# A change to a kernel

A Trainium2 kernel in Tile for eight cores. Each change is traced through the code before it is run; then its result is given, and at the end why.

## The inputs

From the reference program:

~~~python
kernel_name = 'mk_perceiver_d1_seqx_r2_4ba89f'
~~~

The reference program's inputs, by name, type and shape, before any split over the cores:

~~~text
x: bfloat16 [2, 512, 512]
ctx_1024: bfloat16 [2, 8192, 512]
L0_attn_Wq: bfloat16 [512, 512]
L0_attn_Wkv: bfloat16 [512, 128]
L0_attn_Wo: bfloat16 [512, 512]
L0_attn_norm_w: bfloat16 [512]
L0_attn_norm_b: bfloat16 [512]
L0_attn_out_norm_w: bfloat16 [512]
L0_attn_out_norm_b: bfloat16 [512]
L0_ffn_router_w: bfloat16 [8, 512]
L0_ffn_w_gate: bfloat16 [8, 1024, 512]
L0_ffn_w_up: bfloat16 [8, 1024, 512]
L0_ffn_w_down: bfloat16 [8, 512, 1024]
~~~

## The kernel

This version passes the check below.

~~~python
from contextlib import ExitStack
import concourse.bass as bass
from concourse import mybir
F32 = mybir.dt.float32
F16 = mybir.dt.float16
BF16 = mybir.dt.bfloat16
U32 = mybir.dt.uint32
ACT = mybir.ActivationFunctionType
ALU = mybir.AluOpType
AX = mybir.AxisListType
GROUPS = [list(range(8))]
EPS = 1e-5
NF = 8
WAIT = {"PE": 0, "DVE": 0, "ACT": 0, "POOL": 0, "SP": 0.0}
class View:
    def __init__(self, tile, region=None, n=0, chain=()):
        self.tile, self.region, self.n, self.chain = tile, region, n, chain
    def __getitem__(self, idx):
        if self.region is not None:
            return View(self.tile, self.region, self.n, self.chain + (("__getitem__", (idx,), {}),))
        idx = idx if isinstance(idx, tuple) else (idx,)
        region, n = [], 1
        for d, size in enumerate(self.tile.shape):
            i = idx[d] if d < len(idx) else slice(None)
            r = range(size)[i] if isinstance(i, slice) else range(i, i + 1)
            region.append((r[0], r[-1] + 1))
            if d:
                n *= len(r)
        return View(self.tile, region, n, (("__getitem__", (idx,), {}),))
    def __getattr__(self, name):
        if name.startswith("__"):
            raise AttributeError(name)
        def call(*a, **k):
            n = self.n
            if name == "broadcast_to":
                n = 1
                for v in a[0][1:]:
                    n *= v
            return View(self.tile, self.region, n, self.chain + ((name, a, k),))
        return call
    def real(self):
        v = self.tile.get()
        for name, a, k in self.chain:
            v = getattr(v, name)(*a, **k)
        return v
class LazyTile:
    def __init__(self, pool, shape, dtype, name, bufs, tag):
        self.pool, self.shape, self.dtype, self.name, self.bufs, self.tag = pool, list(shape), dtype, name, bufs, tag
        self.handle, self.log, self.ops = None, [], []
    def get(self):
        if self.handle is None:
            kw = {} if self.bufs is None else {"bufs": self.bufs}
            self.handle = self.pool.pool.tile(self.shape, self.dtype, name=self.name, **kw)
        return self.handle
class LazyPool:
    def __init__(self, prog, pool, bufs, psum=False):
        self.prog, self.pool, self.bufs, self.psum, self.tags = prog, pool, bufs, psum, {}
    def tile(self, shape, dtype, name, bufs=None):
        t = LazyTile(self, shape, dtype, name, bufs, self.tags.setdefault(name, []))
        t.line = t.tag
        if self.psum and name in ("r", "m"):
            t.line = self.tags.setdefault((name, self.prog.lane), [])
            t.line.append(t)
        t.limit = bufs or self.bufs
        t.tag.append(t)
        return View(t)
class Op:
    def __init__(self, eng, fn, dur, group, after=0.0):
        self.eng, self.fn, self.dur, self.group, self.after = eng, fn, dur, group, after
        self.preds, self.tiles, self.alts = {}, [], [(eng, fn, dur, None)]
def is16(v):
    return v.tile.dtype in (BF16, F16) and not v.tile.pool.psum
class Prog:
    def __init__(self):
        self.ops, self.group, self.lane = [], 0, 0
    def add(self, eng, fn, dur, reads, writes, after=0.0):
        op = Op(eng, fn, dur, self.group, after)
        i = len(self.ops)
        for v, w in [(v, False) for v in reads] + [(v, True) for v in writes]:
            t = v.tile
            region = None if t.pool.psum else v.region
            for region2, w2, j in t.log:
                if (w or w2) and j != i and (region is None or all(a < d and c < b for (a, b), (c, d) in zip(region, region2))):
                    op.preds[j] = max(op.preds.get(j, 0.0), 1.0 if w and not w2 and self.ops[j].after else 0.0)
            t.log.append((region, w, i))
            if not t.ops or t.ops[-1] != i:
                t.ops.append(i)
            if t not in op.tiles:
                op.tiles.append(t)
        self.ops.append(op)
        return op
    def order(self):
        ops = self.ops
        succ = [[] for _ in ops]
        for i, op in enumerate(ops):
            for j in op.preds:
                succ[j].append(i)
        path = [0.0] * len(ops)
        for i in range(len(ops) - 1, -1, -1):
            path[i] = ops[i].dur + ops[i].after + max([path[k] + 0.15 for k in succ[i]], default=0.0)
        key = [(op.group, -path[i], i) for i, op in enumerate(ops)]
        left = [len(op.preds) for op in ops]
        ready_at = [0.0] * len(ops)
        pend = {e: set() for e in ("PE", "DVE", "ACT", "POOL", "SP")}
        for i, op in enumerate(ops):
            if not left[i]:
                for alt in op.alts:
                    pend[alt[0]].add(i)
        free = dict.fromkeys(pend, 9.0)
        free["SP"] = 9.8
        done, start, table = 0, [None] * len(ops), None
        opened, live, seen, fin = {}, {}, {}, {}
        sp_next = [i for i, op in enumerate(ops) if op.eng == "SP"][::-1]
        while done < len(ops):
            best = None
            for e, cand in pend.items():
                picks = []
                for i in cand:
                    op = ops[i]
                    if e == "SP" and i != sp_next[-1]:
                        continue
                    t0 = max(ready_at[i], free[e])
                    ok = True
                    for t in op.tiles:
                        if t.handle is None and id(t) not in opened:
                            tag = id(t.tag)
                            if t.line[seen.get(id(t.line), 0)] is not t or len(live.setdefault(tag, set())) >= t.limit:
                                ok = False
                                break
                            t0 = max(t0, fin.get(tag, 0.0))
                    if not ok:
                        continue
                    if e == "ACT" and op.alts[0][3] not in (None, table):
                        t0 += 1.28
                    if len(op.alts) > 1:
                        ends = {n: max(t0 if n == e else ready_at[i], free[n]) + d for n, _, d, _ in op.alts}
                        if min(ends, key=ends.get) != e:
                            continue
                    picks.append((t0, key[i], i, e))
                if not picks:
                    continue
                pick = min(picks)
                end = pick[0] + next(alt[2] for alt in ops[pick[2]].alts if alt[0] == e)
                soon = [p for p in picks if p[1] < pick[1] and p[0] - pick[0] < WAIT[e] * (end - p[0])]
                if soon:
                    pick = min(soon, key=lambda p: p[1])
                if best is None or pick[0] < best[0]:
                    best = pick
            t0, _, i, e = best
            op = ops[i]
            op.eng, op.fn, op.dur, op_table = next(alt for alt in op.alts if alt[0] == e)
            for t in op.tiles:
                if id(t) not in opened:
                    tag = id(t.tag)
                    opened[id(t)] = True
                    seen[id(t.line)] = seen.get(id(t.line), 0) + 1
                    live.setdefault(tag, set()).add(id(t))
            dur = op.dur
            table = op_table or table
            start[i] = t0
            free[op.eng] = t0 + dur
            end = t0 + dur
            for alt in op.alts:
                pend[alt[0]].discard(i)
            if op.eng == "SP":
                sp_next.pop()
            for k in succ[i]:
                o = ops[k]
                lat = op.after or (0.0 if op.eng == o.eng == "PE" else 0.13 if op.eng == o.eng else 0.18)
                if o.preds[i]:
                    lat = o.preds[i]
                ready_at[k] = max(ready_at[k], end + lat)
                left[k] -= 1
                if not left[k]:
                    for alt in o.alts:
                        pend[alt[0]].add(k)
            for t in op.tiles:
                t.count = getattr(t, "count", len(t.ops)) - 1
                if t.count == 0:
                    tag = id(t.tag)
                    live[tag].discard(id(t))
                    fin[tag] = max(fin.get(tag, 0.0), end + 0.18)
            done += 1
        self.start = start
        return sorted(range(len(ops)), key=lambda i: (start[i], i))
    def issue(self):
        for i in self.order():
            self.ops[i].fn()
def views(x):
    return [v for v in x if isinstance(v, View)]
def real(x):
    return x.real() if isinstance(x, View) else x
class Engine:
    def __init__(self, prog, name, eng):
        self.prog, self.name, self.eng = prog, name, eng
    def plan(self, m, *a, **k):
        outs = views([a[0]] if a else []) + views([k[x] for x in ("out", "accum_out") if x in k])
        ins_ = views(a[1:]) + views([v for n, v in k.items() if n not in ("out", "accum_out")])
        n, table = outs[0].n, None
        if self.name == "PE":
            dur = max(0.035, max(n, 1) * 0.00051)
        elif self.name == "DVE":
            if m in ("tensor_reduce", "bn_stats", "max", "max_index"):
                n = max(v.n for v in ins_)
            fast = all(is16(v) for v in outs + [v for v in ins_ if v.n > 1])
            if m in ("tensor_copy", "tensor_scalar"):
                rate = 0.25 if fast else 0.5 if all(v.tile.dtype in (BF16, F16) for v in outs + ins_) else 1.0
            elif m == "tensor_tensor":
                rate = 0.5 if fast else 1.0
            else:
                rate = 1.0
            dur = 0.07 + n * 0.00104 * rate + (0.06 if m == "scalar_tensor_tensor" else 0.0)
            if m == "tensor_scalar" and ins_[0].tile.pool.psum:
                dur += 0.07
        elif self.name == "ACT":
            dur = 0.045 + n * 0.0009 + (0.09 if "accum_out" in k else 0.0)
            if m == "activation":
                f = k["func"]
                if not isinstance(k.get("scale", 1.0), float) and n < 128:
                    dur = 0.29
                table = "gelu" if f == ACT.Gelu_apprx_tanh else "exp" if f in (ACT.Exp, ACT.Tanh) else None
        elif k.get("op") == ALU.pow:
            dur = 0.35 + 0.16 * n
        else:
            dur = 0.03 + n * (0.0009 if m == "memset" else 0.0021)
        eng = self.eng
        def fn():
            getattr(eng, m)(*[real(x) for x in a], **{n_: real(v) for n_, v in k.items()})
        return (self.name, fn, dur, table), ins_, outs
    def __getattr__(self, m):
        if m.startswith("__"):
            raise AttributeError(m)
        return lambda *a, **k: either(self.prog, self.plan(m, *a, **k))
def either(prog, *plans):
    op = prog.add(*plans[0][0][:1], None, 0.0, *plans[0][1:])
    op.alts = [p[0] for p in plans]
    op.dur = min(p[0][2] for p in plans)
    return op
def input_shard_spec():
    al = ("core_a", "core_b", "hbm")
    return {
        "ctx_1024": (None, al, None),
        "L0_ffn_w_gate": (None, al, None),
        "L0_ffn_w_up": (None, al, None),
        "L0_ffn_w_down": (None, None, al),
    }
def kernel(tc, ins, outs):
    nc = tc.nc
    x, ctx = ins["x"], ins["ctx_1024"]
    out = outs[0]
    prog = Prog()
    pe, dve, act, pool = (Engine(prog, n, e) for n, e in
                          (("PE", nc.tensor), ("DVE", nc.vector), ("ACT", nc.scalar), ("POOL", nc.gpsimd)))
    with (
        tc.sbuf_pool(name="cst", bufs=1) as cst_,
        tc.sbuf_pool(name="wk", bufs=2) as wk_,
        tc.sbuf_pool(name="sm", bufs=2) as sm_,
        tc.psum_pool(name="ps", bufs=1) as ps_,
    ):
        cst, wk, sm = LazyPool(prog, cst_, 1), LazyPool(prog, wk_, 2), LazyPool(prog, sm_, 2)
        ps = LazyPool(prog, ps_, 1, psum=True)
        def copy(out, in_):
            either(prog, act.plan("copy", out=out, in_=in_), dve.plan("tensor_copy", out=out, in_=in_))
        def sbuf_tt(**k):
            either(prog, dve.plan("tensor_tensor", **k), pool.plan("tensor_tensor", **k))
        def load(out, in_, us, transpose=False, late=1.3):
            f = nc.sync.dma_start_transpose if transpose else nc.sync.dma_start
            return prog.add("SP", lambda: f(out=real(out), in_=real(in_)), us, [], [out], after=late)
        crossed = []
        def send(dst, src, sem, us, **how):
            def fn():
                c = cc[0]
                inc = c.remote_dma_broadcast_einops(dst.real(), src.real(), remote_sem=S[sem], **how)
                c.wait_inc(S[sem], inc, acquire=[dst.real()])
            op = prog.add("POOL", fn, 0.06, [src], [dst], after=us + (2.0 if sem < 4 else 1.1))
            op.preds[opened[0]] = 0.0
            return op
        def send_all(parts, sem, us):
            def fn():
                c = cc[0]
                inc = sum(c.remote_dma_broadcast_einops(d.real(), v.real(), remote_sem=S[sem], **how) for d, v, how in parts)
                c.wait_inc(S[sem], inc, acquire=[d.real() for d, _, _ in parts])
            op = prog.add("POOL", fn, 0.1, [v for _, v, _ in parts], [d for d, _, _ in parts], after=us + 1.1)
            op.preds[opened[0]] = 0.0
        def G():
            return ps.tile([128, 512], F32, name="g", bufs=3)
        def PO():
            return ps.tile([128, 512], F32, name="po", bufs=2)
        def RT(shape=(128, 512), dt=F32):
            return ps.tile(list(shape), dt, name="r", bufs=2)
        def MT(shape=(128, 512), dt=F32):
            return ps.tile(list(shape), dt, name="m", bufs=1)
        xn = [cst.tile([128, 4, 512], BF16, name=f"xn{b}") for b in range(2)]
        cn = [[cst.tile([128, 4, 512], BF16, name=f"cn{b}{c}") for c in range(2)] for b in range(2)]
        ctxT = [[cst.tile([128, 4, 512], BF16, name=f"ctxT{c}" if b == 0 else f"ctxT1{c}") for c in range(2)] for b in range(2)]
        for k in range(4):
            load(xn[0][:, k, :], x[0, k * 128:(k + 1) * 128, :], 0.39)
        xs = cst.tile([128, 512], BF16, name="xs")
        transposes = []
        pid = []
        def load_own(b):
            def fn():
                if not pid:
                    pid.append(nc.sync.partition_id())
                nc.sync.dma_start(out=xs[0:64].real(), in_=x[b, bass.ds(pid[0] * 64, 64), :])
            prog.add("SP", fn, 0.4, [], [xs[0:64]], after=1.5)
        def load_ctxT(b, c):
            transposes.append(load(ctxT[b][c][:], ctx[b, c * 512:(c + 1) * 512, :], 1.87, True))
        def load_cn(b, c):
            load(cn[b][c][:], ctx[b, c * 512:(c + 1) * 512, :].rearrange("(k p) d -> p k d", p=128), 1.57)
        for c in range(2):
            load_ctxT(0, c)
            load_cn(0, c)
        load(xn[1][:], x[1].rearrange("(k p) d -> p k d", p=128), 1.57)
        xT = [cst.tile([128, 4, 512], BF16, name="xT", bufs=2) for b in range(2)]
        transposes.append(load(xT[1][:], x[1], 1.87, True))
        load_ctxT(1, 0)
        load_ctxT(1, 1)
        wgT = cst.tile([128, 4, 1024], BF16, name="wgT")
        wuT = cst.tile([128, 4, 1024], BF16, name="wuT")
        for t, n, c in ((wgT, "gate", 0), (wgT, "gate", 1), (wuT, "up", 0)):
            w_ = ins["L0_ffn_w_" + n][c * 4:(c + 1) * 4].rearrange("e f d -> (e f) d")
            transposes.append(load(t[:, :, c * 512:(c + 1) * 512], w_, 1.87, True))
        warm = cst.tile([128, 512], BF16, name="warm")
        dve.memset(warm[:], 0.0)
        idb = cst.tile([128, 128], BF16, name="idb")
        idf = cst.tile([128, 128], F32, name="idf")
        for t in (idb, idf):
            pool.memset(t[:], 1.0)
            pool.affine_select(out=t[:], in_=t[:], compare_op=ALU.is_equal, fill=0.0, base=0,
                               pattern=[[-1, 128]], channel_multiplier=1)
        mhalf = cst.tile([128, 4], F32, name="mhalf")
        pool.memset(mhalf[:], -0.5)
        idh = cst.tile([128, 128], F16, name="idh")
        pool.tensor_copy(out=idh[:], in_=idf[:])
        onesh = cst.tile([128, 128], F16, name="onesh")
        pool.memset(onesh[:], 1.0)
        nw = cst.tile([128, 4], F32, name="nw")
        nb = cst.tile([128, 4], F32, name="nb")
        rwT = cst.tile([128, 4, 8], BF16, name="rwT")
        csr = cst.tile([128, 8], F32, name="csr")
        def warmup(n):
            t = G()
            for i in range(n):
                pe.matmul(t[:], warm[:, 0:128], warm[:], start=True, stop=True)
        def stats(src, eps1, mul, n):
            st = sm.tile([64, 6], F32, name="st" + n)
            dve.bn_stats(out=st[:], in_=src)
            mv = sm.tile([64, 2], F32, name="mv" + n)
            dve.bn_aggr(out=mv[:], in_=st[:])
            r = sm.tile([64, 1], F32, name="r" + n)
            dve.tensor_scalar(out=r[:], in0=mv[:, 1:2], scalar1=mul, scalar2=eps1, op0=ALU.mult, op1=ALU.add)
            pool.tensor_tensor(out=r[:], in0=r[:], in1=mhalf[0:64, 0:1], op=ALU.pow)
            return mv, r
        recv = [cst.tile([128, 4, 2, 512], BF16, name=f"recv{b}") for b in range(2)]
        kva = [cst.tile([68, 4, 8, 16], F16, name=f"kva{b}") for b in range(2)]
        vv = [cst.tile([128, 4, 64], F16, name=f"vv{b}") for b in range(2)]
        hsa = [cst.tile([128, 2, 8, 2, 64], BF16, name=f"hsa{b}") for b in range(2)]
        wba = [[recv[b][:, 2 * i:2 * i + 2].rearrange("p a h f -> p (a h f)").bitcast(F16)
                .rearrange("p (r e t) -> p r e t", r=8, e=4) for i in range(2)] for b in range(2)]
        CUT = [(0, 2), (2, 3), (3, 4)]
        yr = [[cst.tile([128, j1 - j0, 8, 64], BF16, name=f"yr{b}{i}") for i, (j0, j1) in enumerate(CUT)] for b in range(2)]
        def fsrc(b, i):
            p, a0, a1 = ((0, 0, 2), (64, 0, 1), (64, 1, 2))[i]
            return recv[b][p:p + 64, a0:a1].rearrange("p a h f -> p (a h f)").rearrange("p (r f) -> p r f", r=8)
        fa = [[fsrc(b, i) for i in range(3)] for b in range(2)]
        nmd = cst.tile([128, 4, 128], F16, name="nmd")
        pool.memset(nmd[:], 0.0)
        ones_col = cst.tile([128, 1], F16, name="ones_col")
        pool.memset(ones_col[:], 1.0)
        for b in range(2):
            pool.memset(kva[b][64:68], 1.0)
        shared = [t[:] for t in recv + vv + hsa + yr[0] + yr[1]] + [t[0:64] for t in kva]
        rbm = [cst.tile([128, 2, 512], F32, name=f"rbm{b}") for b in range(2)]
        def prep_x(b, k):
            tp = ps.tile([128, 4, 128], BF16, name="r" if k % 2 or b else "po", bufs=2)
            for j in range(4):
                pe.transpose(tp[:, j, :], xn[b][:, k, j * 128:(j + 1) * 128], idb[:])
            copy(out=xT[b][:, :, k * 128:(k + 1) * 128], in_=tp[:])
        class Rows:
            def __init__(self, b):
                self.b = b
                self.mv = cst.tile([128, 4, 2], F32, name=f"mv4{b}")
                self.rf = cst.tile([128, 2, 4], F32, name=f"rf{b}")
                self.hl = cst.tile([128, 2, 2, 4], F16, name=f"hl{b}")
            def stats(self, k):
                st = sm.tile([128, 6], F32, name=f"sta{k}", bufs=1)
                dve.bn_stats(out=st[:], in_=xn[self.b][:, k, :])
                dve.bn_aggr(out=self.mv[:, k, :], in_=st[:])
            def rstd(self, a, b):
                r = self.rf[:, 0, a:b]
                dve.tensor_scalar(out=r, in0=self.mv[:, a:b, 1], scalar1=EPS, scalar2=None, op0=ALU.add)
                pool.tensor_tensor(out=r, in0=r, in1=mhalf[:, a:b], op=ALU.pow)
            def split(self):
                dve.tensor_tensor(out=self.rf[:, 1, :], in0=self.mv[:, :, 0], in1=self.rf[:, 0, :], op=ALU.mult)
                dve.tensor_copy(out=self.hl[:, 0], in_=self.rf[:])
                dve.tensor_tensor(out=self.hl[:, 1], in0=self.rf[:], in1=self.hl[:, 0], op=ALU.subtract)
            def bc(self, s):
                pb = ps.tile([128, 512], F32, name="r", bufs=2)
                for k in range(4):
                    for i in range(2):
                        pe.matmul(pb[:, k * 128:(k + 1) * 128], self.hl[:, i, s, k:k + 1].broadcast_to((128, 128)), idh[:],
                                  start=(i == 0), stop=(i == 1))
                copy(out=rbm[self.b][:, s, :], in_=pb[:])
        cs = [cst.tile([128, NF], F32, name=f"cs{b}") for b in range(2)]
        def colsum(b, f):
            act.activation(out=warm[:], in_=cn[b][f // 4][:, f % 4, :], func=ACT.Copy, scale=-1.0, accum_out=cs[b][:, f:f + 1])
        def prep1():
            r1 = Rows(1)
            for k in range(4):
                r1.stats(k)
            r1.rstd(0, 4)
            yield 6
            r1.split()
            yield 1
            r1.bc(0)
            r1.bc(1)
            yield 1
            tp = RT((128, 2, 4), BF16)
            for i, nme in enumerate(("norm_w", "norm_b")):
                pe.transpose(tp[:, i, :], rows[nme][:], idb[:4, :4])
            dve.tensor_copy(out=nw[:], in_=tp[:, 0, :])
            dve.tensor_copy(out=nb[:], in_=tp[:, 1, :])
            yield 1
            tp = RT((128, 4, 8), BF16)
            for k in range(4):
                pe.transpose(tp[:, k, :], rw[:, k * 128:(k + 1) * 128], idb[:8, :8])
            dve.tensor_copy(out=rwT[:], in_=tp[:])
            yield 2
            pc = RT((128, 8))
            for k in range(4):
                pe.matmul(pc[:], onesh[:], rwT[:, k, :], start=(k == 0), stop=(k == 3))
            dve.tensor_copy(out=csr[:], in_=pc[:])
            yield 0
        def weight_transposes():
            n_ = 0
            for n in ("up", "down"):
                for e in range(4 if n == "up" else 0, 8):
                    tp = ps.tile([128, 4, 128], BF16, name="g", bufs=3)
                    src = wnat[n, e // 4]
                    for j in range(4):
                        pe.transpose(tp[:, j, :], src[:, e % 4, j * 128:(j + 1) * 128], idb[:])
                    if n == "down":
                        o = wdT[e // 4][:, e % 4, :].rearrange("p (f j) -> p j f", j=4)
                    else:
                        o = wuT[:, :, e * 128:(e + 1) * 128]
                    copy(out=o, in_=tp[:])
                    n_ += 1
                    if n_ % 2 == 0:
                        yield
        pgs, gelus = {}, []
        POOL_F = ()
        GROUP1 = {0: 0, 1: 3}
        def gemms(b, s0):
            hT = cst.tile([128, NF, 512], F16, name="hT", bufs=2)
            po = {}
            xs = {}
            def gemm2(k, f):
                if f == 0:
                    po[k] = PO() if b == 1 or k < 2 else MT() if k == 2 else RT()
                pe.matmul(po[k][:], hT[:, f].rearrange("p (m k) -> p k m", k=4)[:, k], cn[b][f // 4][:, f % 4, :],
                          start=(f == 0), stop=(f == NF - 1))
            def send_part(k):
                pt = wk.tile([128, 2, 512], BF16, name=f"pt{k}", bufs=1)
                copy(out=pt[:, 0], in_=po[k][:])
                dve.tensor_tensor(out=pt[:, 1], in0=po[k][:], in1=pt[:, 0], op=ALU.subtract)
                send(recv[b][:, k], pt[:], s0 + k, 0.73, rearrange="R (S p) h f -> S (R p) h f")
            def scale(f, pg):
                u = wk.tile([128, 512], F32, name="u", bufs=4)
                dve.tensor_tensor(out=u[:], in0=pg[:], in1=rbm[b][:, 0, :], op=ALU.mult)
                xs[f] = u
            def act_mul(f):
                xx = wk.tile([128, 512], F16, name="xx", bufs=4)
                g = wk.tile([128, 512], F16, name="g", bufs=4)
                kw = dict(out=xx[:], in0=rbm[b][:, 1, :], scalar=cs[b][:, f:f + 1], in1=xs.pop(f)[:], op0=ALU.mult, op1=ALU.add)
                if b == 1 and f in POOL_F:
                    mc = wk.tile([128, 512], F32, name="th", bufs=2)
                    act.activation(out=mc[:], in_=rbm[b][:, 1, :], func=ACT.Identity, scale=cs[b][:, f:f + 1])
                    pool.tensor_tensor(out=xx[:], in0=kw["in1"], in1=mc[:], op=ALU.add)
                else:
                    dve.scalar_tensor_tensor(**kw)
                act.activation(out=g[:], in_=xx[:], func=ACT.Gelu_apprx_tanh)
                gelus.append(len(prog.ops) - 1)
                sbuf_tt(out=hT[:, f, :], in0=g[:], in1=xx[:], op=ALU.mult)
            def gemm1(b, f):
                pg = G()
                for k in range(4):
                    pe.matmul(pg[:], ctxT[b][f // 4][:, k, (f % 4) * 128:(f % 4 + 1) * 128], xT[b][:, k, :],
                              start=(k == 0), stop=(k == 3))
                    if k == 1:
                        yield
                pgs[b, f] = pg
            LAG = 4
            NK = 4 if b == 0 else 2
            for f in range(NF):
                prog.group = GROUP1[b]
                if (b, f) not in pgs:
                    yield from gemm1(b, f)
                pg = pgs[b, f]
                colsum(b, f)
                scale(f, pg)
                act_mul(f)
                yield
                prog.group = (0, 3)[b]
                if f >= LAG:
                    for k in range(NK):
                        gemm2(k, f - LAG)
                        if k % 2:
                            yield
            prog.group = (0, 3)[b]
            if b == 0:
                rest = [(k, f) for f in (4, 5) for k in range(4)] + [(k, f) for k in range(4) for f in (6, 7)]
            else:
                rest = [(k, f) for f in range(NF - LAG, NF) for k in range(2)] + [(k, f) for k in range(2, 4) for f in range(NF)]
            for i, (k, f) in enumerate(rest):
                gemm2(k, f)
                if f == NF - 1:
                    send_part(k)
                if i % 2 == 1:
                    yield
        def wide(t, k):
            return t[:, k:k + 2].rearrange("p a t -> p (a t)")
        x2 = [cst.tile([64, 512], F32, name=f"x2{b}") for b in range(2)]
        z0 = cst.tile([128, 512], F16, name="z0")
        hs = cst.tile([128, 512], BF16, name="hs")
        dw = cst.tile([128, 8, 64], F16, name="dw")
        qTas = [cst.tile([68, 8, 64], F16, name=f"qTa{b}") for b in range(2)]
        zT = cst.tile([128, 5, 64], F16, name="zT")
        on = cst.tile([128, 5, 64], F16, name="on")
        oT = cst.tile([128, 5, 64], F16, name="oT")
        x2T = cst.tile([128, 9, 64], BF16, name="x2T")
        x2hl = cst.tile([128, 2, 512], BF16, name="x2hl")
        for t in (zT, on, oT, x2T):
            pool.memset(t[:, t.tile.shape[1] - 1, :], 0.0)
        for t in (z0, hs, dw, xs, x2hl, *qTas):
            pool.memset(t[64:t.tile.shape[0]], 0.0)
        def attention(b, s0):
            x1p = MT() if b == 0 else PO()
            for k in range(4):
                for h in range(2):
                    pe.matmul(x1p[:], sel[:, k:k + 2].rearrange("p k i a -> p (k i a)"), recv[b][:, k, h, :],
                              start=(k == 0 and h == 0), stop=False)
                if k >= 1 and k < 3:
                    yield 2
            pe.matmul(x1p[:], idb[:], xs[:], start=False, stop=True)
            mv, r = stats(x1p[0:64], EPS * EPS, 1.0 + EPS, f"b{b}")
            dve.tensor_scalar(out=z0[0:64], in0=x1p[0:64], scalar1=mv[:, 0:1], scalar2=r[:], op0=ALU.subtract, op1=ALU.mult)
            x1 = wk.tile([64, 512], F32, name="x1", bufs=1)
            copy(out=x1[:], in_=x1p[0:64])
            yield 5
            tz = RT((128, 4, 64))
            for k in range(4):
                pe.matmul(tz[:, k, :], z0[:, k * 128:(k + 1) * 128], idh[:, 0:64], start=True, stop=True)
            for k in range(4):
                either(prog, dve.plan("tensor_scalar", out=zT[:, k, :], in0=tz[:, k, :], scalar1=nw[:, k:k + 1],
                                      scalar2=nb[:, k:k + 1], op0=ALU.mult, op1=ALU.add),
                       act.plan("activation", out=zT[:, k, :], in_=tz[:, k, :], func=ACT.Identity, scale=nw[:, k:k + 1],
                                bias=nb[:, k:k + 1]))
            yield 3
            pk = MT((128, 2, 64))
            for k in range(4):
                pe.matmul(pk[:, 0, :], wkv[:, k, :], zT[:, k, :], start=(k == 0), stop=(k == 3))
            for k in range(4):
                pe.matmul(pk[:, 1, :], wide(zT, k), wkv[:, k, 64:128], start=(k == 0), stop=(k == 3))
            kk = wk.tile([64, 64], F16, name="kk", bufs=1)
            copy(out=kk[:], in_=pk[0:64, 0, :])
            vk = wk.tile([64, 64], F16, name="vk", bufs=1)
            copy(out=vk[:], in_=pk[0:64, 1, :])
            send_all([(kva[b][0:64], kk[:].rearrange("p (j t) -> p j t", j=4), dict(repeat="R p j t -> S p j R t")),
                      (vv[b][:], vk[:].rearrange_multi_partition("(j p) f -> j p f", j=4), dict(repeat="R j p f -> S (R p) j f"))],
                     s0, 0.36)
            qTa = qTas[b]
            pq = RT((128, 4, 64))
            for c in range(4):
                for k in range(4):
                    pe.matmul(pq[:, c, :], wq[:, k, c * 128:(c + 1) * 128], zT[:, k, :], start=(k == 0), stop=(k == 3))
            dve.tensor_scalar(out=qTa[0:64, 0::2, :], in0=pq[0:64], scalar1=0.125, scalar2=None, op0=ALU.mult)
            act.activation(out=qTa[0:64, 1::2, :], in_=pq[64:128], func=ACT.Copy, scale=0.125)
            xb = wk.tile([64, 512], F32, name="xb", bufs=1)
            sbuf_tt(out=xb[:], in0=x1[:], in1=onb[:], op=ALU.add)
            yield 5
            for hp in range(4):
                if hp == 2:
                    yield 2
                s = RT()
                pe.matmul(s[:], qTa[:, 2 * hp:2 * hp + 2, :].rearrange("p a t -> p (a t)"),
                          kva[b][:].rearrange("p j r t -> p (j r t)"), start=True, stop=True)
                dve.tensor_reduce(out=nmd[:, hp, 64 + hp:65 + hp], in_=s[:], axis=AX.X, op=ALU.max, negate=True)
            yield 3
            nmT = MT((128, 4, 128))
            for hp in range(4):
                pe.matmul(nmT[:, hp, :], nmd[:, hp, :], idh[:], start=True, stop=True)
            copy(out=qTa[64:68].rearrange("p (c a) t -> p c (a t)", c=4), in_=nmT[64:68])
            yield 2
            pav = MT((128, 4, 65))
            pj = []
            def scores(j):
                st = RT()
                pe.matmul(st[:], kva[b][:, j].rearrange("p r t -> p (r t)"),
                          qTa[:].rearrange("p h t -> p (h t)"), start=True, stop=True)
                p = wk.tile([128, 512], F16, name="p", bufs=4)
                act.activation(out=p[:], in_=st[:], func=ACT.Exp)
                pj.append(p)
            def av(j):
                for hp in range(4):
                    pe.matmul(pav[:, hp, 0:64], pj[j][:, hp * 128:(hp + 1) * 128], vv[b][:, j, :],
                              start=(j == 0 and hp == 0), stop=False, skip_group_check=True)
                    pe.matmul(pav[:, hp, 64:65], pj[j][:, hp * 128:(hp + 1) * 128], ones_col[:],
                              start=False, stop=(j == 3 and hp == 3), skip_group_check=True)
            scores(0)
            scores(1)
            yield 2
            scores(2)
            scores(3)
            av(0)
            yield 2
            av(1)
            av(2)
            yield 1
            av(3)
            rl = sm.tile([128, 4], F32, name="rl")
            dve.reciprocal(out=rl[:], in_=pav[:, :, 64])
            dve.tensor_tensor(out=on[:, 0:4], in0=pav[:, :, 0:64], in1=rl[:].unsqueeze(2).broadcast_to((128, 4, 64)), op=ALU.mult)
            yield 2
            to = RT((128, 4, 128))
            for hp in range(4):
                pe.matmul(to[:, hp, :], wide(on, hp), idh[:], start=True, stop=True)
            copy(out=oT[0:64, 0:4], in_=to[0:64, :, 0:64])
            copy(out=oT[64:128, 0:4], in_=to[0:64, :, 64:128])
            yield 2
            po = RT()
            for c in range(4):
                pe.matmul(po[:], wide(oT, c), wo[:, c, :], start=(c == 0), stop=(c == 3))
            mv, r = stats(po[0:64], EPS, 1.0, f"c{b}")
            t = wk.tile([64, 512], F32, name="t", bufs=1)
            dve.scalar_tensor_tensor(out=t[:], in0=po[0:64], scalar=mv[:, 0:1], in1=onw[:], op0=ALU.subtract, op1=ALU.mult)
            dve.scalar_tensor_tensor(out=x2[b][0:64], in0=t[:], scalar=r[:], in1=xb[:], op0=ALU.mult, op1=ALU.add)
            yield 4
        def router(b, s0, s1):
            copy(out=x2hl[0:64, 0], in_=x2[b][:])
            sbuf_tt(out=x2hl[0:64, 1], in0=x2[b][:], in1=x2hl[0:64, 0], op=ALU.subtract)
            th = MT((128, 8, 64))
            for h in range(2):
                for k in range(4):
                    pe.matmul(th[:, h * 4 + k, :], x2hl[:, h, k * 128:(k + 1) * 128], idb[:, 0:64], start=True, stop=True)
            mv, r = stats(x2[b][0:64], EPS, 1.0, f"d{b}")
            dve.tensor_scalar(out=hs[0:64], in0=x2[b][0:64], scalar1=mv[:, 0:1], scalar2=r[:], op0=ALU.subtract, op1=ALU.mult)
            copy(out=x2T[:, 0:8], in_=th[:])
            yield 3
            tb = RT((128, 4, 64))
            for k in range(4):
                pe.matmul(tb[:, k, :], hs[:, k * 128:(k + 1) * 128], idb[:, 0:64], start=True, stop=True)
            for i in range(2):
                hsb = wk.tile([128, 2, 64], BF16, name=f"hsb{i}", bufs=1)
                copy(out=hsb[:], in_=tb[:, 2 * i:2 * i + 2])
                send(hsa[b][:, i], hsb[:], s0 if i == 0 else s1, 0.73, repeat="R p k t -> S p R k t")
            pl = MT((128, 8))
            for k in range(8):
                pe.matmul(pl[:], wide(x2T, k), rwT[:, k % 4, :], start=(k == 0), stop=(k == 7))
            lg = sm.tile([64, 8], F32, name="lg")
            dve.scalar_tensor_tensor(out=lg[:], in0=csr[0:64], scalar=mv[:, 0:1], in1=pl[0:64], op0=ALU.mult, op1=ALU.subtract)
            dve.tensor_scalar(out=lg[:], in0=lg[:], scalar1=r[:], scalar2=-1.0, op0=ALU.mult, op1=ALU.mult)
            top = sm.tile([64, 8], F32, name="top")
            dve.max(out=top[:], in_=lg[:])
            ix = sm.tile([64, 8], U32, name="ix")
            dve.max_index(out=ix[:], in_max=top[:], in_values=lg[:])
            ixf = sm.tile([64, 2], F32, name="ixf")
            dve.tensor_copy(out=ixf[:], in_=ix[:, 0:2])
            S28 = (64, 2, 8)
            lg2 = lg[:].unsqueeze(1).broadcast_to(S28)
            tm2 = top[:, 0:2].unsqueeze(2).broadcast_to(S28)
            oh = sm.tile([64, 2, 8], F32, name="oh")
            dve.tensor_tensor(out=oh[:], in0=iota8[0:64].unsqueeze(1).broadcast_to(S28),
                              in1=ixf[:].unsqueeze(2).broadcast_to(S28), op=ALU.is_equal)
            d = sm.tile([64, 2, 8], F32, name="d")
            dve.tensor_tensor(out=d[:], in0=lg2, in1=tm2, op=ALU.subtract)
            e = sm.tile([64, 2, 8], F32, name="e")
            dve.tensor_scalar(out=e[:], in0=d[:], scalar1=0.0, scalar2=None, op0=ALU.min)
            act.activation(out=e[:], in_=e[:], func=ACT.Exp)
            fa_ = sm.tile([64, 2, 8], F32, name="fa_")
            dve.scalar_tensor_tensor(out=fa_[:], in0=lg2, scalar=-1.0, in1=tm2, op0=ALU.mult, op1=ALU.max)
            kp = sm.tile([64, 2, 8], F32, name="kp")
            dve.scalar_tensor_tensor(out=kp[:], in0=fa_[:], scalar=-0.02, in1=d[:], op0=ALU.mult, op1=ALU.is_le)
            dve.scalar_tensor_tensor(out=kp[:, 1], in0=oh[:, 0], scalar=1.0, in1=kp[:, 1], op0=ALU.is_lt, op1=ALU.mult)
            dve.tensor_tensor(out=e[:], in0=e[:], in1=kp[:], op=ALU.mult)
            sg = sm.tile([64, 2], F32, name="sg")
            dve.tensor_reduce(out=sg[:], in_=e[:], axis=AX.X, op=ALU.add)
            dve.tensor_scalar(out=sg[:], in0=sg[:], scalar1=2.0, scalar2=None, op0=ALU.mult)
            dve.reciprocal(out=sg[:], in_=sg[:])
            W = sm.tile([64, 8], F32, name="W")
            dve.tensor_scalar(out=W[:], in0=oh[:, 0], scalar1=sg[:, 0:1], scalar2=None, op0=ALU.mult)
            dve.scalar_tensor_tensor(out=W[:], in0=oh[:, 1], scalar=sg[:, 1:2], in1=W[:], op0=ALU.mult, op1=ALU.add)
            dve.tensor_tensor(out=dw[0:64], in0=idh[0:64, 0:64].unsqueeze(1).broadcast_to((64, 8, 64)),
                              in1=W[:].unsqueeze(2).broadcast_to((64, 8, 64)), op=ALU.mult)
            yield 5
            pw = RT()
            pe.matmul(pw[:], onesh[:], dw[:].rearrange("p e t -> p (e t)"), start=True, stop=True)
            for i in range(2):
                wb = wk.tile([128, 4, 64], F16, name=f"wb{i}", bufs=1)
                copy(out=wb[:].rearrange("p e t -> p (e t)"), in_=pw[:, i * 256:(i + 1) * 256])
                send(wba[b][i], wb[:], s0 + 1 + i, 1.46, repeat="R p e t -> S p R e t")
            yield 0
        def moe(b, s0):
            ha = cst.tile([128, 8, 512], BF16, name="hT", bufs=2)
            for e in range(8):
                pg, pu = G(), PO()
                for w_, p_ in ((wgT, pg), (wuT, pu)):
                    for k in range(4):
                        pe.matmul(p_[:].rearrange("p (r t) -> p r t", r=8), w_[:, k, e * 128:(e + 1) * 128],
                                  hsa[b][:, k // 2, :, k % 2, :], start=(k == 0), stop=(k == 3))
                        if k % 2:
                            yield
                th = wk.tile([128, 512], F32, name="th", bufs=2)
                act.activation(out=th[:], in_=pg[:], func=ACT.Tanh, scale=0.5)
                a = wk.tile([128, 512], F32, name="u", bufs=4)
                dve.scalar_tensor_tensor(out=a[:], in0=th[:], scalar=1.0, in1=pg[:], op0=ALU.add, op1=ALU.mult)
                m = wk.tile([128, 512], F32, name="m", bufs=2)
                dve.tensor_tensor(out=m[:], in0=a[:], in1=pu[:], op=ALU.mult)
                sbuf_tt(out=ha[:, e, :].rearrange("p (r t) -> p r t", r=8), in0=m[:].rearrange("p (r t) -> p r t", r=8),
                                   in1=wba[b][e // 4][:, :, e % 4, :], op=ALU.mult)
            for i, (j0, j1) in enumerate(CUT):
                prog.group += 0.1
                n = j1 - j0
                ys = wk.tile([128, 8, n, 64], BF16, name=f"ys{i}", bufs=1)
                py = [PO() if jj == 0 else G() for jj in range(n)]
                order = [(jj, e) for jj in range(n) for e in range(8)]
                for n_, (jj, e) in enumerate(order):
                    j = j0 + jj
                    pe.matmul(py[jj][:], wdT[e // 4][:, e % 4, j * 128:(j + 1) * 128], ha[:, e, :], start=(e == 0), stop=(e == 7))
                    if e == 7:
                        v = py[jj][:].rearrange("p (r t) -> p r t", r=8)
                        if n == 1:
                            act.copy(out=ys[:, 0:4, jj, :], in_=v[:, 0:4])
                            dve.tensor_copy(out=ys[:, 4:8, jj, :], in_=v[:, 4:8])
                        else:
                            copy(out=ys[:, :, jj, :], in_=v)
                send(yr[b][i][:], ys[:], s0 + i, 0.37 * n, rearrange="R p S j t -> S p j R t")
        ov = out.rearrange("b (r t) d -> b t r d", r=8)
        def home(b, s0):
            for i, (j0, j1) in enumerate(CUT):
                n = j1 - j0
                pz = RT((128, n * 128))
                for jj in range(n):
                    for R in range(0, 8, 2):
                        pe.matmul(pz[:, jj * 128:(jj + 1) * 128], yr[b][i][:, jj, R:R + 2, :].rearrange("p r t -> p (r t)"), idb[:], start=(R == 0), stop=(R == 6),
                                  skip_group_check=True)
                c_ = slice(j0 * 128, j1 * 128)
                prog.group += 0.01
                fo = wk.tile([64, n * 128], BF16, name=f"fo{i}", bufs=1)
                dve.tensor_tensor(out=x2[b][:, c_], in0=pz[0:64], in1=x2[b][:, c_], op=ALU.add)
                dve.tensor_tensor(out=fo[:], in0=pz[64:128], in1=x2[b][:, c_], op=ALU.add)
                send(fa[b][i], fo[:], s0 + i, 0.37 * n, repeat="R p f -> S p R f")
                prog.add("SP", lambda s_=fa[b][i], d_=ov[b][:, :, c_]: nc.sync.dma_start(out=d_, in_=s_.real()), 0.4, [fa[b][i]], [])
        cc, S = [None], []
        def open_collective():
            cc[0] = es.enter_context(tc.collective(replica_groups=GROUPS, shared_outs=[v.real() for v in shared], sems=30))
            S.extend(cc[0].sems)
        load_cn(1, 0)
        load_cn(1, 1)
        load_own(0)
        rows = {}
        for i, n in enumerate(["norm_w", "norm_b"]):
            t = cst.tile([4, 128], BF16, name=n + "r")
            load(t[:], ins["L0_attn_" + n].rearrange("(k p) -> k p", p=128), 0.2)
            rows[n] = t
        rw = cst.tile([8, 512], BF16, name="rw")
        load(rw[:], ins["L0_ffn_router_w"][:, :], 0.2)
        wkv = cst.tile([128, 4, 128], BF16, name="wkv")
        load(wkv[:], ins["L0_attn_Wkv"].rearrange("(k p) d -> p k d", p=128), 0.73)
        wq = cst.tile([128, 4, 512], BF16, name="wq")
        load(wq[:], ins["L0_attn_Wq"].rearrange("(k p) d -> p k d", p=128), 1.57)
        onw = cst.tile([64, 512], BF16, name="onw")
        load(onw[:], ins["L0_attn_out_norm_w"].rearrange("(o d) -> o d", o=1).broadcast_to((64, 512)), 0.2)
        onb = cst.tile([64, 512], BF16, name="onb")
        load(onb[:], ins["L0_attn_out_norm_b"].rearrange("(o d) -> o d", o=1).broadcast_to((64, 512)), 0.2)
        wo = cst.tile([128, 4, 512], BF16, name="wo")
        load(wo[:], ins["L0_attn_Wo"].rearrange("(k p) d -> p k d", p=128), 1.57)
        sel = cst.tile([128, 5, 16, 4], BF16, name="sel")
        pool.memset(sel[:], 0.0)
        selm = cst.tile([128, 16], F32, name="selm")
        iota8 = cst.tile([128, 8], F32, name="iota8")
        pool.iota(iota8[:], pattern=[[1, 8]], base=0, channel_multiplier=0, allow_small_or_imprecise_dtypes=True)
        def run(gen):
            for _ in gen:
                pass
        prog.group = 0
        warmup(5)
        dummy = cst.tile([128, 1], F32, name="dummy")
        act.activation(out=dummy[:], in_=idf[:, 0:1], func=ACT.Gelu_apprx_tanh)
        dve.tensor_reduce(out=selm[:], in_=idf[:].rearrange("p (r i) -> p i r", r=8), axis=AX.X, op=ALU.add)
        for k in range(4):
            pool.tensor_copy(out=sel[:, k, :, k], in_=selm[:])
        r0 = Rows(0)
        for k in range(4):
            prep_x(0, k)
            r0.stats(k)
            if k == 2:
                r0.rstd(0, 3)
        r0.rstd(3, 4)
        r0.split()
        r0.bc(0)
        r0.bc(1)
        opened = [len(prog.ops)]
        op = prog.add("POOL", open_collective, 0.3, [], [], after=4.5)
        for i, o in enumerate(prog.ops):
            if o in transposes:
                op.preds[i] = 0.0
        run(gemms(0, 0))
        prog.group = 1
        run(prep1())
        prog.group = 2
        run(attention(0, 4))
        load_own(1)
        wnat = {}
        for n, tags in (("up", ("", "cn01")), ("down", ("xn0", "rbm0"))):
            for c in range(1 if n == "up" else 0, 2):
                t = cst.tile([128, 4, 512], BF16, name=tags[c])
                for e in range(4):
                    w_ = ins["L0_ffn_w_" + n][c * 4 + e]
                    if n == "down":
                        load(t[:, e, :].rearrange("p (j f) -> p j f", j=4), w_.rearrange("(p j) f -> p j f", p=128), 0.39)
                    else:
                        load(t[:, e, :], w_, 0.39)
                wnat[n, c] = t
        prog.group = 3
        run(gemms(1, 5))
        prog.group = 2
        op = act.activation(out=dummy[:], in_=idf[:, 0:1], func=ACT.Exp)
        for i in gelus:
            op.preds[i] = 0.0
        run(router(0, 9, 28))
        prog.group = 5
        wdT = [cst.tile([128, 4, 512], BF16, name="xT", bufs=2) for i in range(2)]
        run(weight_transposes())
        prog.group = 4
        prog.lane = 1
        run(attention(1, 12))
        run(router(1, 25, 29))
        prog.group = 6
        prog.lane = 0
        run(moe(0, 13))
        prog.group = 7
        home(0, 16)
        prog.group = 8
        run(moe(1, 19))
        prog.group = 10
        home(1, 22)
        with tc.manual_schedule(), ExitStack() as es:
            prog.issue()
~~~

## The check

Each version is built for the chip and then run in the instruction-level simulator with its race detector on. The run must end, and the outputs must be finite and agree with the reference within bounds. A version can fail by a data race, a semaphore race, a deadlock, NaN or inf, wrong values, a read of memory that it has not written, or a refusal by the build. The simulator fills memory that was never written with NaN and refuses most reads of bytes that still belong to an earlier tile. Tile gives a tile its slot at its first write; tiles of one tag take their slots in the order in which the code first writes them, while other ready work may be reordered; a deadlock over slots is found when the kernel is built.

## Change 1, to the kernel above

~~~diff
--- before.py
+++ after.py
@@ -334,7 +334,6 @@
         idh = cst.tile([128, 128], F16, name="idh")
         pool.tensor_copy(out=idh[:], in_=idf[:])
         onesh = cst.tile([128, 128], F16, name="onesh")
-        pool.memset(onesh[:], 1.0)
         nw = cst.tile([128, 4], F32, name="nw")
         nb = cst.tile([128, 4], F32, name="nb")
         rwT = cst.tile([128, 4, 8], BF16, name="rwT")
@@ -365,11 +364,7 @@
             return recv[b][p:p + 64, a0:a1].rearrange("p a h f -> p (a h f)").rearrange("p (r f) -> p r f", r=8)
         fa = [[fsrc(b, i) for i in range(3)] for b in range(2)]
         nmd = cst.tile([128, 4, 128], F16, name="nmd")
-        pool.memset(nmd[:], 0.0)
         ones_col = cst.tile([128, 1], F16, name="ones_col")
-        pool.memset(ones_col[:], 1.0)
-        for b in range(2):
-            pool.memset(kva[b][64:68], 1.0)
         shared = [t[:] for t in recv + vv + hsa + yr[0] + yr[1]] + [t[0:64] for t in kva]
         rbm = [cst.tile([128, 2, 512], F32, name=f"rbm{b}") for b in range(2)]
         def prep_x(b, k):
@@ -483,7 +478,7 @@
                 gelus.append(len(prog.ops) - 1)
                 sbuf_tt(out=hT[:, f, :], in0=g[:], in1=xx[:], op=ALU.mult)
             def gemm1(b, f):
-                pg = G()
+                pg = {3: MT, 4: RT}.get(f, G)() if b == 0 else G()
                 for k in range(4):
                     pe.matmul(pg[:], ctxT[b][f // 4][:, k, (f % 4) * 128:(f % 4 + 1) * 128], xT[b][:, k, :],
                               start=(k == 0), stop=(k == 3))
@@ -530,10 +525,19 @@
         oT = cst.tile([128, 5, 64], F16, name="oT")
         x2T = cst.tile([128, 9, 64], BF16, name="x2T")
         x2hl = cst.tile([128, 2, 512], BF16, name="x2hl")
-        for t in (zT, on, oT, x2T):
-            pool.memset(t[:, t.tile.shape[1] - 1, :], 0.0)
-        for t in (z0, hs, dw, xs, x2hl, *qTas):
-            pool.memset(t[64:t.tile.shape[0]], 0.0)
+        def clear(after):
+            n = len(prog.ops)
+            pool.memset(nmd[:], 0.0)
+            pool.memset(ones_col[:], 1.0)
+            pool.memset(onesh[:], 1.0)
+            for b in range(2):
+                pool.memset(kva[b][64:68], 1.0)
+            for t in (xs, z0, zT, *qTas, on, oT, x2hl, x2T, hs, dw):
+                part = t[:, t.tile.shape[1] - 1, :] if t.tile in (zT.tile, on.tile, oT.tile, x2T.tile) else t[64:t.tile.shape[0]]
+                pool.memset(part, 0.0)
+            pool.iota(iota8[:], pattern=[[1, 8]], base=0, channel_multiplier=0, allow_small_or_imprecise_dtypes=True)
+            for op in prog.ops[n:]:
+                op.preds[after] = 0.0
         def attention(b, s0):
             x1p = MT() if b == 0 else PO()
             for k in range(4):
@@ -757,7 +761,6 @@
             S.extend(cc[0].sems)
         load_cn(1, 0)
         load_cn(1, 1)
-        load_own(0)
         rows = {}
         for i, n in enumerate(["norm_w", "norm_b"]):
             t = cst.tile([4, 128], BF16, name=n + "r")
@@ -779,7 +782,6 @@
         pool.memset(sel[:], 0.0)
         selm = cst.tile([128, 16], F32, name="selm")
         iota8 = cst.tile([128, 8], F32, name="iota8")
-        pool.iota(iota8[:], pattern=[[1, 8]], base=0, channel_multiplier=0, allow_small_or_imprecise_dtypes=True)
         def run(gen):
             for _ in gen:
                 pass
@@ -794,12 +796,12 @@
         for k in range(4):
             prep_x(0, k)
             r0.stats(k)
-            if k == 2:
-                r0.rstd(0, 3)
-        r0.rstd(3, 4)
+        r0.rstd(0, 4)
+        pow0 = len(prog.ops) - 1
         r0.split()
         r0.bc(0)
         r0.bc(1)
+        clear(pow0)
         opened = [len(prog.ops)]
         op = prog.add("POOL", open_collective, 0.3, [], [], after=4.5)
         for i, o in enumerate(prog.ops):
~~~

### Trace

1. The diff, hunk by hunk.
   - Hunk 1 drops the `onesh` memset.
   - Hunk 2 drops the memsets of `nmd`, `ones_col` and `kva[b][64:68]`.
   - Hunk 3 lets `gemm1` for b=0 take its PSUM tile from `MT` at f=3 and `RT` at f=4, instead of `G`.
   - Hunk 4 replaces two memset loops with a function `clear(after)`, which holds all the moved memsets and the `iota8` iota, each with an extra predecessor `after`.
   - Hunk 5 deletes `load_own(0)`.
   - Hunk 6 deletes the early `iota8` iota.
   - Hunk 7 merges `rstd(0, 3)` and `rstd(3, 4)` into `rstd(0, 4)`, records `pow0`, and calls `clear(pow0)` before `opened`.

2. Hunks 1, 2 and 6: is every dropped write restored before its first reader? `clear` writes `nmd[:]`, `ones_col[:]`, `onesh[:]`, both `kva[b][64:68]` and `iota8[:]`. Their readers are `prep1` (`onesh`), `attention` (`nmd`, `kva`, `ones_col`) and `router` (`iota8`, `onesh`). All are generated by calls after `clear(pow0)`, so `add` finds the writes in `t.log` and records predecessors. The values and partition ranges equal the old ones. The six places are covered.

3. Hunk 4, names. `clear` reads `iota8`, which is assigned before the call at the bottom. `t.tile.shape[1] - 1` gives index 4 for `zT`, `on`, `oT` (5 blocks) and 8 for `x2T` (9 blocks). The other branch gives 64:128 for `xs`, `z0`, `x2hl`, `hs`, `dw` and 64:68 for `qTas`. The old loops covered the same eleven tiles. GpSimd memsets on SBUF are legal, and none of these tiles is PSUM.

4. Can `op.preds[after] = 0.0` close a cycle? `pow0 = len(prog.ops) - 1` is taken straight after `rstd(0, 4)`, whose last statement is `pool.tensor_tensor(... op=ALU.pow)`. The index is below `n`, so every new edge points backward. `succ` and `left` are built from `preds` later, in `order`, so the edges count. No cycle arises.

5. Hunk 7. `rstd(0, 4)` reads `self.mv[:, 0:4, 1]` and `mhalf[:, 0:4]`. The four `stats(k)` calls come before it, and `mhalf` is [128, 4]. `split` then reads the complete `rf[:, 0, :]`. The result matches the two-part form.

6. Hunk 3: can the PSUM slots block? Tag `m` has 1 buffer and tag `r` has 2. With b=0, f=3 opens an `m` tile, which dies at `scale(3)`. The next `m` tile is `po[2]`, created at f=4 by `gemm2(2, 0)`. `scale(3)` needs the four matmuls and `rbm[0]`, and neither depends on `po[2]`.
   On tag `r`, the line is `prep_x` for k=1 and k=3, then the two `bc` tiles, then f=4's tile, then `po[3]`. The tile of f=4 needs one slot, so it can open once one of the earlier tiles is copied out. It dies at `scale(4)`, and `po[3]` takes the other slot. `prep1`'s tiles follow in line order. There is no circular hold. Every other f uses `G`, and the tiles are [128, 512] F32, one 2 KiB bank each. The bank count is unchanged.

7. `kva` rows 64:68 are now written from `clear`, possibly after `open_collective`, which calls `v.real()` on `kva[b][0:64]`. The handle is made by whichever comes first, and the memset touches rows 64 to 67 only, outside the shared rows 0:64. How the collective treats a tile with no earlier local write is not in the printed lines, but `recv` and `hsa` already enter that way. Nothing here decides the verdict.

8. Hunk 5: who writes `xs[0:64]` for batch 0? The only writer of those rows is the function inside `load_own(b)`: `nc.sync.dma_start(out=xs[0:64].real(), in_=x[b, ...])`. The old code called it twice: `load_own(0)` after `load_cn(1, 1)`, and `load_own(1)` after `run(attention(0, 4))`. The diff removes the first, and no plus line anywhere adds it back. The hunk offsets agree with that: +4 before hunk 5 (757 to 761), +3 at hunk 6 (779 to 782), +2 at hunk 7 (794 to 796), so no unseen insertion lies between them.

9. Does another statement fill those rows? `clear` writes `xs[64:128]` only. The name `xs` inside `gemms` is a local dictionary, `xs = {}`, so `xs[f] = u` does not touch the SBUF tile. Rows 0 to 63 therefore have no writer before `attention(0, 4)`.

10. The reader. `attention(0)` issues `pe.matmul(x1p[:], idb[:], xs[:], start=False, stop=True)` over all 128 partitions and 512 columns. Could `load_own(1)` run earlier and hide the hole? Its op is added after that matmul. In `add`, the matmul's logged read of region 0:128 overlaps the write 0:64, so the load receives the matmul as a predecessor. `order` cannot release the load before the matmul has been scheduled, so the rows stay unwritten on every schedule.

11. Consequence. The memset on rows 64 to 127 gives the tile its slot, so the tile exists, but 64 of its 128 partitions hold the NaN fill. The contraction runs over all 128 partitions, and zero entries of `idb` times NaN are still NaN, so `x1p`, then `bn_stats`, `z0` and everything later would be NaN. The read of unwritten bytes comes first and the NaN follows from it.

12. Weighing. Hunks 1 to 4, 6 and 7 close on the lines quoted. Hunk 5 leaves a certain fault on every schedule: the batch 0 residual rows are never loaded before the first attention reads them. The forecast is a failure as a read of memory never written, with NaN as its downstream form if only values were examined.

Verdict before the run: it reads memory that it has not written, or goes out of bounds (chance of passing: 3 in 100).

### Result

The version read memory that it had not written, or went out of bounds.

~~~text
concourse.bass_interp.WorkerFailure: Worker process crashed during simulation: 1 (exit code 1), 2 (exit code 1), 3 (exit code 1), 4 (exit code 1), 5 (exit code 1), 6 (exit code 1), 8 (exit code 1)
Worker 1 raised RuntimeError: Attempt to read data for sbuf tensor xs_195 (id: 25) accessed memory that's partially uninitialized
(The other workers' errors are in this exception's `raised`, and on stderr.)
~~~

## Trying a fix

Steps 8 to 11 of the trace already found this fault. The message names `xs_195` as partially uninitialized: rows 0 to 63 lost their only writer before `attention(0, 4)` with `load_own(0)`, while `clear` fills rows 64 to 127. A repair must supply that load before `attention(0, 4)`; its former place keeps the SP queue's order.

~~~diff
--- before.py
+++ after.py
@@ -762,4 +762,5 @@
         load_cn(1, 0)
         load_cn(1, 1)
+        load_own(0)
         rows = {}
         for i, n in enumerate(["norm_w", "norm_b"]):
~~~

The load is again added before the matmul that reads `xs[:]`, so that matmul waits for it. It writes rows 0 to 63 and the memset in `clear` writes rows 64 to 127, so they are disjoint, and no tile is added to the space total. What remains open is whatever the crash hid: the late memsets beside the open collective. They hold on the printed lines, so a pass is likely. Chance of passing: 91 in 100.

The patched version passed the check.

The pass confirms that the missing load was the failing version's only fault that the check could see; the patched version was not run on a chip. It cures that fault, adds only the order that the kernel had before the change (the matmul waits for the load, and the load has its old place among the SP loads), and gives up one part of the change, the removal of `load_own(0)` from the early SP loads. By the code, a call after `clear(pow0)` and before `run(attention(0, 4))` would serve too.

## Why change 1 failed

The deciding rule, that a plain matmul's read of memory never written fails in the simulator, comes from the stated check and the message. Before the change the call `load_own(0)` stood ahead of `run(attention(0, 4))`, so `add` made the matmul a successor of the load.

A chip would be harmed too: by the code, leftover SBUF contents would be added into `x1p` in place of batch 0's residual, giving wrong output (not run).

The trace in hindsight. The trace reached the real cause. Steps 8 to 10 decided it, and they hold.

Step 6 recomputes: `m` has 1 buffer, `r` has 2, and its list of `r` tiles is complete up to `po[3]`; the later ones follow in line order. Its phrase "once one of the earlier tiles is copied out" is loose: by the line order and the limit of 2, the tile of f=4 opens once all four earlier `r` tiles have opened and three of them are released. Its conclusion, that there is no circular hold, stands.

The offsets in step 8 (+4, +3, +2) also recompute. The result settles that the read check fires before any NaN is reported. Step 7's doubt about `kva` is closed for the simulator by the patched version, which keeps those lines and passes.

To carry over. When a change moves a group of initialising writes, list for each tile every writer by partition range, and confirm that a deleted load is issued again, or that another write gives its rows the right data, before their first read; a memset of the other half of the tile does not stand in for it.
